# A change to a kernel

A Trainium2 kernel in raw Bass. Each change is traced through the code before it is run; then its result is given, and at the end why.

## The inputs

From the reference program:

~~~python
kernel_name = 'mk_conv_preact_d2_conv_nhwc64_85dc10'
_drawn_inputs = setup_inputs
def setup_inputs(seed: int = 0):
    np.random.seed(seed)
    _w = jnp.asarray
    def _rec_inputs():
        import jax
        import jax.numpy as jnp
        _gk = jax.random.key(seed)
        x = -0.000125 + 0.9999 * jax.random.normal(jax.random.fold_in(_gk, 1), (8, 256, 256, 64), jnp.float32)
        return x
    x = _rec_inputs()
    def _L0_conv_setup():
        import jax, jax.numpy as jnp
        import numpy as np
        MODES = 16
        DIMS = 2
        WIDTH = 64
        key = jax.random.key(seed)
        k1, k2, k3, k4 = jax.random.split(key, 4)
        scale = 1.0 / (np.sqrt(2.0) * WIDTH * WIDTH)
        bound = np.sqrt(1.0 / WIDTH)
        x = jax.random.normal(k1, (8, 256, 256, WIDTH), dtype=jnp.float32)
        conv = scale * jax.random.normal(k2, (2, MODES, MODES, WIDTH, WIDTH), dtype=jnp.float32)
        skip_kernel = jax.random.uniform(k3, (WIDTH, WIDTH), minval=-bound, maxval=bound, dtype=jnp.float32)
        skip_bias = jax.random.uniform(k4, (WIDTH,), minval=-bound, maxval=bound, dtype=jnp.float32)
        return {'x': x, 'conv': conv, 'skip_kernel': skip_kernel, 'skip_bias': skip_bias}
    _L0_conv_all = _L0_conv_setup()
    _L0_conv_in = {k: v for k, v in _L0_conv_all.items() if k in ('conv', 'skip_kernel', 'skip_bias', )}
    del _L0_conv_all
    def _L1_conv_setup():
        import jax, jax.numpy as jnp
        import numpy as np
        def _complex_matmul_2d(a, w):
            wr, wi = (w[..., 0], w[..., 1])
            ar, ai = (jnp.real(a), jnp.imag(a))
            out_r = jnp.einsum('bixy,ioxy->boxy', ar, wr) - jnp.einsum('bixy,ioxy->boxy', ai, wi)
            out_i = jnp.einsum('bixy,ioxy->boxy', ai, wr) + jnp.einsum('bixy,ioxy->boxy', ar, wi)
            return out_r + 1j * out_i
        key = jax.random.key(seed)
        ks = jax.random.split(key, 5)
        B, M, N, C, NM = (16, 256, 256, 64, 32)
        x = jax.random.normal(ks[0], (B, M, N, C), dtype=jnp.float32)
        fw_scale = 1.0 / (C * C) ** 0.5 * 0.5
        fw1 = jax.random.normal(ks[1], (C, C, NM, NM, 2), dtype=jnp.float32) * fw_scale
        fw2 = jax.random.normal(ks[2], (C, C, NM, NM, 2), dtype=jnp.float32) * fw_scale
        W = jax.random.normal(ks[3], (C, C), dtype=jnp.float32) * (1.0 / C ** 0.5)
        b = jnp.zeros((C,), dtype=jnp.float32)
        return {'x': x, 'fw1': fw1, 'fw2': fw2, 'W': W, 'b': b}
    _L1_conv_all = _L1_conv_setup()
    _L1_conv_in = {k: v for k, v in _L1_conv_all.items() if k in ('fw1', 'fw2', 'W', 'b', )}
    del _L1_conv_all
    return {
        "x": x,
        "L0_conv_conv": _L0_conv_in["conv"],
        "L0_conv_skip_kernel": _L0_conv_in["skip_kernel"],
        "L0_conv_skip_bias": _L0_conv_in["skip_bias"],
        "L1_conv_fw1": _L1_conv_in["fw1"],
        "L1_conv_fw2": _L1_conv_in["fw2"],
        "L1_conv_W": _L1_conv_in["W"],
        "L1_conv_b": _L1_conv_in["b"],
    }
def setup_inputs(seed=0):
    import zlib
    import numpy as np
    out = dict(_drawn_inputs(seed))
    spreads = {'L1_conv_b': (0.0, 0.1)}
    factors = {'L0_conv_conv': 200.0, 'L1_conv_fw1': 200.0, 'L1_conv_fw2': 200.0, 'L1_conv_W': 200.0}
    for name, (base, spread) in spreads.items():
        noise = np.random.default_rng([zlib.crc32(name.encode()), seed]).standard_normal(out[name].shape)
        drawn = base * np.exp(spread * noise) if base else spread * noise
        out[name] = jnp.asarray(drawn.astype(out[name].dtype))
    for name, factor in factors.items():
        out[name] = (out[name] * factor).astype(out[name].dtype)
    return out
~~~

## The kernel

This version passes the check below. Parts that the changes do not touch are left out, as marked.

~~~python
from contextlib import ExitStack
import numpy as np
import concourse.bass as bass
from concourse import mybir
F32 = mybir.dt.float32
F16 = mybir.dt.float16
ALU = mybir.AluOpType
ACT = mybir.ActivationFunctionType
AX = mybir.AxisListType
N = 256
C = 64
P = 128
# ... lines 13 to 20 left out
KC = 4
OH = C // 2
class Memory:
    def __init__(self, nc):
        self.nc, self.stack = nc, ExitStack()
    def sb(self, name, shape, dt=F32):
        return self.stack.enter_context(self.nc.sbuf_tensor(name, shape, dt))
    def ps(self, name, shape, dt=F32):
        return self.stack.enter_context(self.nc.psum_tensor(name, shape, dt))
# ... lines 30 to 35 left out
def load_constants(nc, pairs):
    with Memory(nc) as m:
        landed = m.sem("constants_landed")
        with nc.Block() as block:
            @block.sync
            def _(sp):
# ... lines 42 to 44 left out
def pass_1(nc, B, x, modes_x, gram, rows_dft, cols_dft, eye):
    with Memory(nc) as m:
# ... lines 47 to 49 left out
        turned = m.sb("rows_turned", [P, P, C])
        modes = m.sb("modes", [P, K1 // 2, 2 * K1])
        row_ps = [m.ps(f"row_ps{i}", [P, ROW_W, C]) for i in range(2)]
        gram_ps = m.ps("gram_ps", [P, 512])
        turn_ps = [m.ps(f"turn_ps{i}", [P, TURN_C, P]) for i in range(2)]
        mode_ps = [m.ps(f"mode_ps{i}", [P, K1 // 4, 2 * K1]) for i in range(2)]
        landed = [[m.sem(f"stage_landed{s}_{i}") for i in range(QUADS)] for s in range(2)]
# ... lines 57 to 80 left out
        def _(sp):
            with sp.Fori(0, B) as b:
                for t in range(STEPS):
                    for i in range(QUADS):
                        hh, blk = divmod(i, 2)
                        sp.wait_ge(low, (b * STEPS + t) * QUADS + i + 1)
                        sp.dma_start(
                            stage[t % 2][i][:, :, :],
                            x[bass.ds(b, 1), hh * P:(hh + 1) * P, blk * P + t * CW:blk * P + (t + 1) * CW, :]
# ... lines 90 to 93 left out
        def _(act):
# ... lines 95 to 106 left out
            def take_turn(b, s):
# ... lines 108 to 111 left out
                nc.scalar.activation(turned[:, :, c:c + TURN_C], turn_ps[0][:, :, :].rearrange("p c n -> p n c"),
# ... lines 113 to 118 left out
            def store_modes(b, last):
                act.wait_ge(modes_taken, 2 * b + 4)
                for q in range(2):
                    dst = modes_x[b:b + 1] if last else modes_x[bass.ds(b, 1), :, :, :, :]
# ... lines 123 to 154 left out
        def _(dve):
# ... lines 156 to 163 left out
            def split(b, t, i):
                dve.wait_ge(high, (b * STEPS + t) * QUADS + i + 1)
                v = parts[t % 2]
                nc.vector.tensor_tensor(v[:, i, :, C:2 * C], stage[t % 2][i][:, :, :], v[:, i, :, 0:C],
                                        ALU.subtract).then_inc(low, 1)
# ... lines 169 to 175 left out
            def take_turn(b, s):
# ... lines 177 to 180 left out
                nc.vector.tensor_copy(turned[:, :, c:c + TURN_C],
                                      turn_ps[1][:, :, :].rearrange("p c n -> p n c")).then_inc(turn_taken[1], 1)
            def take_gram(b):
                dve.wait_ge(parts_used, (b + 1) * STEPS + 2)
                nc.vector.tensor_copy(gram[:, bass.ds(b, 1), :].rearrange("p o c -> p (o c)"),
                                      gram_ps[:, 0:2 * C]).then_inc(gram_taken, 1)
            def take_modes(b):
                dve.wait_ge(modes_ready, 2 * b + 3)
                dve.wait_ge(modes_stored, 32 * b + 1)
                nc.vector.tensor_scalar(modes[:, K1 // 4:, :], mode_ps[1][:, :, :], 1 / 256, None,
                                        ALU.mult).then_inc(modes_taken, 1)
# ... lines 192 to 218 left out
        def _(pe):
            def row_products(b, t, half):
                pe.wait_ge(rows_taken[half], b * STEPS + t + 1)
                v = parts[t % 2]
                n = 0
                for hh in range(HALVES):
                    if half == 0:
                        pe.wait_ge(low, (b * STEPS + t) * QUADS + 2 * (hh + 1) + 2 * QUADS)
                    for p, q in ((0, 0), (0, 1), (1, 0)):
                        for blk in range(2):
                            last = nc.tensor.matmul(
                                row_ps[half][blk * C:(blk + 1) * C, :, :], rows_dft[:, hh, q, :],
                                v[:, 2 * hh + blk, half * ROW_W:(half + 1) * ROW_W, p * C:(p + 1) * C],
# ... lines 232 to 234 left out
            def gram_products(b, t, half):
                if t == 0 and half == 0:
                    pe.wait_ge(gram_taken, b + 1)
                for w in range(half * ROW_W, (half + 1) * ROW_W):
                    for hh in range(HALVES):
                        first = (t, w, hh) == (0, 0, 0)
                        final = (t, w, hh) == (STEPS - 1, CW - 1, HALVES - 1)
                        for blk in range(2):
                            col = parts[t % 2][:, 2 * hh + blk, w, :]
                            last = nc.tensor.matmul(gram_ps[blk * C:(blk + 1) * C, 0:2 * C], col[:, 0:C], col,
                                                    start=first, stop=final)
                if half == 1:
                    last.then_inc(parts_used, 1)
            def turn(b, parity, s):
# ... lines 249 to 251 left out
                for i in range(2):
                    pe.wait_ge(turn_taken[i], b * TURN_STEPS + s + 1)
                    for c in range(TURN_C):
                        last = nc.tensor.transpose(turn_ps[i][:, c, :],
                                                   rows[parity][:, (2 * s + i) * TURN_C + c, :], eye[:, :])
                    last.then_inc(turn_ready, 1)
            def columns(b, s):
# ... lines 259 to 261 left out
                for kp in range(s * KP_STEP, (s + 1) * KP_STEP):
# ... lines 263 to 266 left out
                    for blk in range(2):
                        for ri in range(2):
                            at = blk * C + ri * K1 + 2 * kp
                            last = nc.tensor.matmul(mode_ps[i][:, j, :],
                                                    turned[:, at:at + 2, :].rearrange("p k c -> p (k c)"),
# ... lines 272 to 275 left out
            def image(b, parity, lag, last):
                for t in range(STEPS):
                    for half in range(2):
                        row_products(b, t, half)
                        gram_products(b, t, half)
                        s = 2 * t + half
# ... lines 282 to 293 left out
def fw_chunk(fw, at, part):
    return fw.rearrange("i o x y r -> i o (x y r)")[:, part * OH:(part + 1) * OH, at:at + KC * 2 * K1]
def norm_0(nc, B, gram, apply, modes_x, planes_d, x1_modes, fw, fw_first, w):
    MODES = K0 * K0
    MC = 64
    MB = 32
    XB = 8
    xm = x1_modes
    with Memory(nc) as m:
# ... lines 303 to 310 left out
        A = m.sb("A", [P, B, C])
# ... lines 312 to 320 left out
        xm_parts = [m.sb(f"xm_parts{i}", [C, 2, 512], F16) for i in range(2)]
        plane_parts = m.sb("plane_parts", [B * K0, 3, 2, K0, C], F16)
        zeros = m.sb("zeros", [B * (K1 - K0), (ROWS - COS_0) * C], F16)
        ps_products = m.ps("ps_products", [P, 512])
        ps_small = m.ps("ps_small", [P, 512])
        ps_mix = [m.ps(f"ps_mix{i}", [P, 512]) for i in range(2)]
        ps_apply = [m.ps(f"ps_apply{i}", [P, 512]) for i in range(2)]
        ps_plane = [m.ps(f"ps_plane{i}", [P, XB, C]) for i in range(2)]
# ... lines 329 to 343 left out
        apply_ready = m.sem("apply_ready")
# ... lines 345 to 355 left out
        zeroed = m.sem("plane_zeroed")
# ... lines 357 to 361 left out
        BANKS = MODES // MB
# ... lines 363 to 372 left out
        def _(sp):
# ... lines 374 to 391 left out
                                     plane_parts[:, plane, part, first:, :].rearrange("p k c -> p (k c)"),
                                     ).then_inc(planes_stored, 16)
            for i in range(2):
                sp.wait_ge(x1_ready[i], B // 2)
            sp.wait_ge(planes_stored, 16 * 8)
            sp.wait_ge(fw_landed, 32)
        @block.gpsimd
# ... lines 399 to 407 stand in the diff
                                   zeros[:, :]).then_inc(zeros_stored, 16)
            for t in range(6):
                pool.wait_ge(plane_taken, 2 * (t + 1))
                high, low = plane_slots(t)
                nc.gpsimd.tensor_tensor(low, planes[t % 2][:, :, :], high, ALU.subtract).then_inc(plane_split, 1)
            pool.wait_ge(zeros_stored, 16 * 4)
        @block.scalar
        def _(act):
            for b in range(B):
                act.dma_start(xm[C:, b, 0:K0, :, :], modes_x[b, :, 0:K0]).then_inc(modes_landed, 16)
            for n in range(2):
# ... lines 419 to 426 left out
                def high(t):
                    nc.scalar.activation(xm_parts[t % 2][:, 0, :], piece(t), ACT.Copy, scale=1 / 16).then_inc(xm_high, 1)
# ... lines 429 to 431 left out
                for t in range(PIECES):
                    act.wait_ge(U_ready, t + 1)
                    nc.scalar.activation(piece(t), ps_apply[t % 2][0:C, :], ACT.Copy).then_inc(U_taken, 1)
# ... lines 435 to 443 left out
        def _(dve):
            count = [0]
            def step(ins):
                count[0] += 1
                ins.then_inc(chain, 1)
                dve.wait_ge(chain, count[0])
            def norm(n, rows):
                dve.wait_ge(means_ready, n + 1)
                step(nc.vector.tensor_copy(means[0:rows, :, :].rearrange("p s b -> p (s b)"), ps_small[0:rows, 0:2 * B]))
                step(nc.vector.tensor_tensor(var[0:rows, :], means[0:rows, 0, :], means[0:rows, 0, :], ALU.mult))
                step(nc.vector.tensor_tensor(var[0:rows, :], means[0:rows, 1, :], var[0:rows, :], ALU.subtract))
                nc.vector.tensor_scalar(var[0:rows, :], var[0:rows, :], 0.0, EPS, ALU.max, ALU.add).then_inc(var_ready, 1)
                dve.wait_ge(std_ready, n + 1)
                step(nc.vector.reciprocal(rstd[0:rows, :], std[0:rows, :]))
                step(nc.vector.tensor_tensor(std[0:rows, :], rstd[0:rows, :], rstd[0:rows, :], ALU.mult))
                step(nc.vector.tensor_tensor(std[0:rows, :], std[0:rows, :], var[0:rows, :], ALU.mult))
                step(nc.vector.tensor_scalar(std[0:rows, :], std[0:rows, :], -0.5, 1.5, ALU.mult, ALU.add))
                step(nc.vector.tensor_tensor(rstd[0:rows, :], rstd[0:rows, :], std[0:rows, :], ALU.mult))
                nc.vector.scalar_tensor_tensor(out=shift[0:rows, :], in0=means[0:rows, 0, :], scalar=-1.0,
                                               in1=rstd[0:rows, :], op0=ALU.mult, op1=ALU.mult).then_inc(shift_ready, 1)
                dve.wait_ge(shift_ready, n + 1)
            dve.wait_ge(products_ready, 1)
            step(nc.vector.tensor_copy(products[:, :, :].rearrange("p b c -> p (b c)"), ps_products[:, 0:B * C]))
            for b in range(B):
                ins = nc.vector.tensor_tensor(scratch[:, b, :], products[:, b, :], w["eye_twice"][:, :], ALU.mult)
            step(ins)
            step(nc.vector.tensor_reduce(sums[:, 1, :], scratch[:, :, :], AX.X, ALU.add))
            step(nc.vector.tensor_scalar(sums[:, 1, :], sums[:, 1, :], 1 / N / N, None, ALU.mult))
            dve.wait_ge(modes_landed, 32 * B)
            nc.vector.tensor_scalar(sums[:, 0, :], xm[:, :, 0, 0, 0], 1 / N, None, ALU.mult).then_inc(sums_ready, 1)
            norm(0, P)
            for b in range(B):
                ins = nc.vector.scalar_tensor_tensor(out=A[:, b, :], in0=w["skip"][:, :], scalar=rstd[:, b:b + 1],
                                                     in1=w["eye_twice"][:, :], op0=ALU.mult, op1=ALU.add)
            ins.then_inc(A_ready, 1)
            for b in range(B):
                for d in range(2):
                    rows = slice(d * C, (d + 1) * C)
                    for r in range(2):
                        src = xm[rows, b, 0:K0, r if d == 0 else 1 - r, 0:K0]
                        dst = mixed_in[rows, :, r, b].rearrange("p (x y) -> p x y", x=K0)
                        nc.vector.tensor_scalar(dst, src, rstd[rows, b:b + 1], -1.0 if (d, r) == (1, 0) else 1.0,
                                                ALU.mult, ALU.mult)
            dve.wait_ge(const_ready, 1)
            step(nc.vector.tensor_scalar(const[:, :], ps_small[0:C, 64:64 + B], w["skip_bias"][:, 0:1], float(N),
                                         ALU.add, ALU.mult))
            for d in range(2):
                rows = slice(d * C, (d + 1) * C)
                ins = nc.vector.scalar_tensor_tensor(out=mixed_in[rows, 0, d, :], in0=shift[rows, :], scalar=float(N),
# ... lines 493 to 506 stand in the diff
            for t in range(BANKS):
                for n in pieces_of(t):
                    dve.wait_ge(xm_high, n + 1)
                    v = xm_parts[n % 2]
                    nc.vector.scalar_tensor_tensor(out=v[:, 1, :], in0=piece(n), scalar=1 / 16, in1=v[:, 0, :],
                                                   op0=ALU.mult, op1=ALU.subtract).then_inc(xm_split, 1)
                dve.wait_ge(mix_ready, t + 1)
                for odd in range(2):
                    v = ps_mix[t % 2][odd * C:(odd + 1) * C, 0:MB * B].rearrange("p (k r b) -> p k r b", r=2, b=B)
                    for r in range(2):
                        for x0 in range(MB // K0):
                            modes = v[:, x0 * K0 // 2:(x0 + 1) * K0 // 2, r, :].rearrange("p k b -> p b k")
                            nc.vector.tensor_copy(S[:, r, t * MB // K0 + x0, :, odd::2], modes)
                            ins = nc.vector.tensor_scalar(S_weighted[:, r, t * MB // K0 + x0, :, odd::2], modes, 2.0, None,
                                                          ALU.mult)
                ins.then_inc(mix_taken, 1)
            dve.wait_ge(mix_taken, BANKS)
            step(nc.vector.tensor_tensor(S[:, 0, 0, :, 0], S[:, 0, 0, :, 0], const[:, :], ALU.add))
# ... lines 525 to 527 left out
            step(nc.vector.tensor_copy(S_weighted[:, :, :, :, 0], S[:, :, :, :, 0]))
            step(nc.vector.tensor_scalar(flat(S_real), flat(S_weighted), 0.5, None, ALU.mult))
            nc.vector.tensor_copy(S_real[:, 0, 0, :, 0], S[:, 0, 0, :, 0])
            step(nc.vector.memset(S_real[:, 1, 0, :, 0], 0.0))
            dve.wait_ge(U_taken, 4 * B)
            for b in range(B):
                for r in range(2):
                    ins = nc.vector.tensor_tensor(xm[0:C, b, 0:K0, r, 0:K0], xm[0:C, b, 0:K0, r, 0:K0],
                                                  S_real[:, r, :, b, :], ALU.add)
            step(ins)
            for b in range(B):
                for r in range(2):
                    ins = nc.vector.scalar_tensor_tensor(out=S_real[:, r, :, b, :], in0=xm[0:C, b, 0:K0, r, 0:K0],
                                                         scalar=2.0, in1=S_real[:, r, :, b, :], op0=ALU.mult,
                                                         op1=ALU.subtract)
            step(ins)
            step(nc.vector.tensor_tensor(flat(S_real), flat(S_real), flat(S_weighted), ALU.mult))
            step(nc.vector.tensor_reduce(cross_sum[:, :], S_real[:, :, :, :, :].rearrange("p r x b y -> p b (r x) y"),
                                         AX.XY, ALU.add))
            dve.wait_ge(square_ready, 1)
            step(nc.vector.tensor_tensor(cross_sum[:, :], cross_sum[:, :], ps_small[0:C, 128:128 + B], ALU.add))
            nc.vector.tensor_scalar(sums[0:C, 0, :], xm[0:C, :, 0, 0, 0], 1 / N, None, ALU.mult).then_inc(sums_ready, 1)
            nc.vector.tensor_scalar(sums[0:C, 1, :], cross_sum[:, :], 1 / N / N, None, ALU.mult).then_inc(sums_ready, 1)
            norm(1, C)
            nc.vector.scalar_tensor_tensor(out=xm[0:C, :, 0, 0, 0], in0=means[0:C, 0, :], scalar=float(-N),
                                           in1=xm[0:C, :, 0, 0, 0], op0=ALU.mult, op1=ALU.add).then_inc(centered, 1)
            dve.wait_ge(centered, 1)
            for b in range(0, B, 2):
                v = xm[0:C, b, :, :, :].rearrange("p x r y -> p (x r y)")
                nc.vector.tensor_scalar(v, v, rstd[0:C, b:b + 1], None, ALU.mult).then_inc(x1_ready[0], 1)
        @block.tensor
        def _(pe):
# ... lines 560 to 567 left out
            nc.tensor.matmul(ps_small[0:C, 64:64 + B], w["skip"][0:C, :], shift[0:C, :],
                             start=True, stop=True).then_inc(const_ready, 1)
            pe.wait_ge(A_ready, 1)
            for b in range(B):
                last = nc.tensor.matmul(ps_products[0:C, b * C:(b + 1) * C], products[0:C, b, :], A[0:C, b, :],
                                        start=True, stop=True)
            last.then_inc(GA_ready, 1)
# ... lines 575 to 586 stand in the diff
            for t in range(BANKS):
                k = t * MB // MC
                if t * MB % MC == 0:
                    pe.wait_ge(weights_landed[k % 2], 32 * (k // 2 + 1))
                if t >= 2:
                    pe.wait_ge(mix_taken, t - 1)
                for j in range(MB):
# ... lines 594 to 610 left out
            for t in range(6):
# ... lines 612 to 614 left out
                r, eye = ((0, "eye"), (1, "eye"), (0, "minus_eye"))[plane]
                for x in range(XB):
                    last = nc.tensor.matmul(ps_plane[t % 2][0:B * K0, x, :],
                                            S[:, r, q * XB + x, :, :].rearrange("c b y -> c (b y)"), w[eye][0:C, 0:C],
# ... lines 619 to 623 left out
def mixing_1(nc, B, x1_modes, fw, fw_first, mixed):
    SL = 2
    MG = K1 // 4
# ... lines 627 to 629 left out
    BANKS = 4
    TURN = 8
    with Memory(nc) as m:
# ... lines 633 to 636 left out
        ps = [m.ps(f"mix_ps{i}", [P, MG, 2 * OH]) for i in range(BANKS)]
        landed = [m.sem(f"fw_landed{i}") for i in range(SL)]
        zeroed = m.sem("zeroed")
# ... lines 640 to 657 left out
        def _(sp):
# ... lines 659 to 676 left out
        def _(act):
            def store(chunk):
                act.wait_ge(taken, (chunk + 1) * CHUNK_STEPS + BANKS)
                for k in range(KC):
                    t, x = divmod(chunk * KC + k, TURN)
                    at, q = K1 // TURN - (x > 0) - t, -x % TURN
                    for j in range(4):
                        act.dma_start(mixed[1, :, :, at, j * MG:(j + 1) * MG, q, :].rearrange("b r y w -> (b r) y w"),
# ... lines 685 to 695 left out
        def _(pool):
# ... lines 697 to 701 left out
            for i in range(KC):
                nc.gpsimd.memset(blocks[i][0:C, 1, :, :, :], 0.0).then_inc(zeroed, 1)
                place(i)
            nc.gpsimd.memset(zeros[:, :], 0.0).then_inc(zeroed, 1)
            pool.wait_ge(zeroed, KC + 1)
# ... lines 707 to 714 left out
        def _(pe):
            with pe.Fori(0, K1 // TURN) as t:
                for i in range(TURN // KC):
                    for part in range(PASSES):
                        n = i * PASSES + part
                        pe.wait_ge(landed[n % SL], 32 * (t * (TURN // KC * PASSES // SL) + n // SL + 1))
                        for k in range(KC):
                            step = n * KC + k
                            if part == 0:
                                pe.wait_ge(placed_0, t * TURN + i * KC + k + 1)
                                pe.wait_ge(placed_1, t * TURN + i * KC + k + 1)
                                if step < KC:
                                    pe.wait_ge(zeroed, k + 1)
                                    pe.wait_ge(zeroed_1, k + 1)
                            pe.wait_ge(taken, t * (TURN * PASSES) + step + 1)
                            for g in range(MG):
                                for j in range(4):
                                    y = MG * j + g
                                    last = nc.tensor.matmul(
                                        ps[step % BANKS][32 * j:32 * j + R, g, :],
# ... lines 735 to 738 left out
        def quadrants():
            return [slice(32 * j, 32 * j + R) for j in range(4)] if R < 32 else [slice(0, P)]
        @block.vector
        def _(dve):
# ... lines 743 to 752 left out
            for chunk in range(CHUNKS_1):
# ... lines 754 to 757 left out
                for part in range(PASSES):
                    for k in range(KC):
                        step = part * KC + k
                        dve.wait_ge(ready, chunk * CHUNK_STEPS + step + 1)
                        for rows in quadrants():
                            last = nc.vector.tensor_copy(out[i][rows, :, k, part * 2 * OH:(part + 1) * 2 * OH],
                                                         ps[step % BANKS][rows, :, :])
# ... lines 765 to 771 left out
S1 = slice(2, P, 4)
C1_AGAIN = slice(3, P, 4)
C0 = slice(0, P, 8)
S0 = slice(1, P - 8, 8)
C1_FIRST = P - 7
def spread(j, n):
    return slice(j, j + 8 * (n - 1) + 1, 8)
PARTS_IN = 8
def relay_part(nc, D, by_channel, n):
    part = slice(n * C // PARTS_IN, (n + 1) * C // PARTS_IN)
    v = by_channel[:, part, :]
# ... lines 783 to 789 left out
def project_1(nc, B, mixed, planes_d, w, D, by_channel, planes_landed, planes_turned):
    Q = K1 // 4 + 1
    STEP = 3
# ... lines 793 to 796 left out
    with Memory(nc) as m:
# ... lines 798 to 800 left out
        turned = [m.sb(f"turned{i}", [P, STEP, P]) for i in range(2)]
        out = [m.sb(f"project_out{i}", [P, 2, 2, 2, Q, C], F16) for i in range(2)]
        ps_turn = [m.ps(f"ps_turn{i}", [P, STEP, P]) for i in range(2)]
        ps_out = [m.ps(f"ps_out{i}", [P, STEP, 2, C]) for i in range(4)]
# ... lines 805 to 843 left out
        def _(sp):
# ... lines 845 to 854 left out
        def _(pool):
            for b in range(B):
# ... lines 857 to 861 left out
                if 2 <= b < 2 + PARTS_IN // 2:
                    for n in range(2 * (b - 2), 2 * (b - 1)):
                        relay_part(nc, D, by_channel, n).then_inc(planes_turned, 1)
# ... lines 865 to 867 left out
        def _(dve):
            def combine(b):
# ... lines 870 to 873 left out
                for f in range(2):
                    nc.vector.tensor_tensor(T[f][:, :, 0, :], v[:, f, 0, :, :, 0], v[:, f, 1, :, :, 1],
                                            ALU.subtract).then_inc(combined, 1)
                    nc.vector.tensor_tensor(T[f][:, :, 1, :], v[:, f, 0, :, :, 1], v[:, f, 1, :, :, 0],
                                            ALU.add).then_inc(combined, 1)
            def add_up(b):
# ... lines 880 to 882 left out
                for h, op in enumerate((ALU.add, ALU.subtract)):
# ... lines 884 to 892 left out
            for b in range(B):
                for s in range(STEPS):
# ... lines 895 to 897 left out
                    for g in range(2):
                        last = nc.vector.scalar_tensor_tensor(out=low[:, g], in0=ps_out[n % 4][:, :, g, :],
                                                              scalar=PROJECT_SCALE, in1=high[:, g], op0=ALU.mult,
                                                              op1=ALU.subtract)
# ... lines 902 to 907 left out
        def _(pe):
            def turn(n):
# ... lines 910 to 914 left out
                for j in range(STEP):
                    h, q = divmod(s * STEP + j, Q)
                    last = nc.tensor.transpose(ps_turn[n % 2][:, j, :],
                                               GH[b % 2][:, q, h, :, :].rearrange("p r c -> p (r c)"), w["eye"][:, :])
                last.then_inc(turn_ready, 1)
            turn(0)
            for n in range(B * STEPS):
# ... lines 922 to 926 left out
                for j in range(STEP):
                    h = (n % STEPS * STEP + j) // Q
                    first = n % STEPS == 0 and j == 0
                    last = nc.tensor.matmul(ps_out[n % 4][:, j, :, :].rearrange("p a c -> p (a c)"),
                                            turned[n % 2][:, j, :], w["project"][:, h, :], start=True, stop=not first)
                    if first:
                        nc.tensor.matmul(ps_out[n % 4][:, 0, 0, :], w["eye"][0:1, :], w["bias_n"][0:1, :],
# ... lines 934 to 936 left out
        def _(act):
            def take_turn(n):
# ... lines 939 to 941 left out
                nc.scalar.activation(turned[n % 2][:, :, :], ps_turn[n % 2][:, :, :], ACT.Copy).then_inc(turn_taken, 1)
# ... lines 943 to 960 left out
WB = 128
BLOCKS = N // WB
COPIES = 7
W2 = 32
UW = 8
UNITS = W2 // UW
CHUNKS = HALVES * N // W2
U = CHUNKS * UNITS
UB = U // BLOCKS
X_SLOTS = 4
Y_SLOTS = 4
GC = 4
GROUPS_2 = C // GC
LAST_TABLES = ("eye", "waves_w", "waves_h1", "waves_h0")
TURN_GROUPS = 2
PARTS_2 = GROUPS_2 // TURN_GROUPS
TILE_SHAPE = [P, WB // UW, C, UW]
def pass_2(nc, B, x, y, apply, planes, w, D, by_channel, planes_landed, planes_turned):
    with Memory(nc) as m:
        high_tile = [m.sb(f"high_tile{t}", TILE_SHAPE, F16) for t in range(BLOCKS)]
        low_tile = [m.sb(f"low_tile{t}", TILE_SHAPE, F16) for t in range(BLOCKS)]
        tile_0 = [m.sb(f"tile_0{t}", TILE_SHAPE, F16) for t in range(BLOCKS)]
        x_in = [m.sb(f"x_in{i}", [P, W2, C]) for i in range(X_SLOTS)]
        turned = [m.sb(f"x_turned{i}", [P, 2, UW // 2, P], F16) for i in range(2)]
        relu = [m.sb(f"relu{i}", [P, UW, C]) for i in range(2)]
# ... lines 986 to 992 stand in the diff
        col_high = m.sem("col_high")
        col_taken = m.sem("col_taken")
        tiles_filled = m.sem("tiles_filled")
        x_landed = [m.sem(f"x_landed{i}") for i in range(X_SLOTS)]
        turn_ready = m.sem("x_turn_ready")
        turn_high = m.sem("x_turn_high")
        turn_split = m.sem("x_turn_split")
        wave_ready = m.sem("wave_ready")
        relu_ready = m.sem("relu_ready")
        y_ready = m.sem("y_ready")
        y_done = m.sem("y_done")
        y_stored = [m.sem(f"y_stored{i}") for i in range(Y_SLOTS)]
        block = m.stack.enter_context(nc.Block())
        def chunk_at(ch):
            return ch // HALVES, ch % HALVES
# ... lines 1008 to 1010 left out
        def group_number(b, t, g):
            return (b * BLOCKS + t) * GROUPS_2 + g
        @block.sync
        def _(sp):
            def load(b, ch):
                wq, hh = chunk_at(ch)
                sp.wait_ge(turn_ready, (b * CHUNKS + ch + 1) * UNITS)
                sp.dma_start(x_in[ch % X_SLOTS][:, :, :],
                             x[bass.ds(b, 1), hh * P:(hh + 1) * P, wq * W2:(wq + 1) * W2, :]
                             .rearrange("o h w c -> h (o w) c")).then_inc(x_landed[ch % X_SLOTS], 16)
            def load_planes(b):
                v = planes[bass.ds(b, 1)].rearrange("o q g y k c -> (o q g y) k c")
                sp.wait_ge(planes_turned, PARTS_2 * b)
                sp.dma_start(D[:, :, :], v).then_inc(planes_landed, 16)
            def fill_tiles(b, t):
                sp.wait_ge(col_taken, group_number(b, t, GROUPS_2 - 1) + 3)
                high, low, zero = high_tile[t], low_tile[t], tile_0[t]
                for dst, src in ((low[C1_AGAIN], high[S1]),
                                 (zero[spread(0, K0)], high[C0]), (zero[spread(1, K0 - 1)], high[S0]),
                                 (zero[spread(2, K0)], low[C0]), (zero[spread(3, K0 - 1)], low[S0]),
                                 (zero[spread(4, K0 - 1)], high[spread(8, K0 - 1)]), (zero[spread(5, K0 - 1)], high[S0])):
                    sp.dma_start(dst, src).then_inc(tiles_filled, 16)
            def image(b, last):
                for ch in range(CHUNKS):
                    wq, hh = chunk_at(ch)
                    sp.wait_ge(y_done, b * U + (ch + 1) * UNITS + 2)
                    sp.dma_start(y[bass.ds(b, 1), hh * P:(hh + 1) * P, wq * W2:(wq + 1) * W2, :]
                                 .rearrange("o h w c -> h (o w) c"),
                                 y_out[ch % Y_SLOTS][:, :, :]).then_inc(y_stored[ch % Y_SLOTS], 16)
                    if ch + X_SLOTS < CHUNKS:
                        load(b, ch + X_SLOTS)
                    elif not last:
                        load(b + 1, ch + X_SLOTS - CHUNKS)
                    if (ch + 1) * UNITS == GROUPS_2:
# ... lines 1045 to 1047 left out
                    if (ch + 1) * UNITS == UB + GROUPS_2 and not last:
                        fill_tiles(b + 1, 0)
            for i in range(Y_SLOTS):
                sp.sem_inc(y_stored[i], 1)
            for n in range(X_SLOTS):
                load(0, n)
            sp.wait_ge(tiles_cleared, BLOCKS)
            fill_tiles(0, 0)
            for b in range(B):
                image(b, b == B - 1)
            for i in range(Y_SLOTS):
                sp.wait_ge(y_stored[i], 16 * B * CHUNKS // Y_SLOTS + 1)
        def columns_of(v, g):
            return v[:, :, g * GC:(g + 1) * GC, :].rearrange("p k c w -> p k (c w)")
        def column_bank(g):
            return ps_col[g % 2][:, :, :, :].rearrange("p k c w -> p k (c w)")
        @block.gpsimd
        def _(pool):
            for t in range(BLOCKS):
                nc.gpsimd.memset(tile_0[t][:, :, :, :], 0.0).then_inc(tiles_cleared, 1)
            for b in range(1, B):
                pool.wait_ge(planes_landed, 16 * (b + 1))
                pool.wait_ge(col_ready, group_number(b - 1, BLOCKS - 1, GROUPS_2 - 1) + 1)
                for n in range(PARTS_2):
                    relay_part(nc, D, by_channel, n).then_inc(planes_turned, 1)
        @block.scalar
        def _(act):
            def columns(b, t, g):
                act.wait_ge(col_ready, group_number(b, t, g) + 1)
                nc.scalar.activation(columns_of(high_tile[t], g), column_bank(g), ACT.Copy, scale=1 / 16).then_inc(col_high, 1)
            def split(b, u):
                act.wait_ge(turn_ready, b * U + u + 1 + X_SLOTS * UNITS)
                act.wait_ge(y_ready, b * U + u + 1)
                nc.scalar.activation(turned[u % 2][:, 0, :, :], ps_turn[u % 2][:, :, :], ACT.Copy).then_inc(turn_high, 1)
            def image(b, last):
                for u in range(U):
                    if u + 1 < U:
                        split(b, u + 1)
                    elif not last:
                        split(b + 1, 0)
                    act.wait_ge(wave_ready, b * U + u + 1)
                    act.wait_ge(y_done, b * U + u + 1)
                    nc.scalar.activation(relu[u % 2][:, :, :], ps_wave[u % 2][:, :, :].rearrange("p c w -> p w c"), ACT.Relu,
                                         scale=1 / 16).then_inc(relu_ready, 1)
                    if group_of(u):
                        ahead, t, g = group_of(u)
                        if not ahead:
                            columns(b, t, g)
                        elif not last:
                            columns(b + 1, t, g)
            act.sem_inc(relu_ready, 2)
            for g in range(GROUPS_2):
                columns(0, 0, g)
# ... lines 1101 to 1104 left out
        def _(dve):
            dve.sem_inc(col_taken, 2)
            dve.sem_inc(turn_split, 2)
            dve.sem_inc(y_done, 2)
            def columns(b, t, g):
                dve.wait_ge(col_high, group_number(b, t, g) + 1)
                nc.vector.scalar_tensor_tensor(out=columns_of(low_tile[t], g), in0=column_bank(g),
                                               scalar=1 / 16, in1=columns_of(high_tile[t], g),
                                               op0=ALU.mult, op1=ALU.subtract).then_inc(col_taken, 1)
            def split(b, u):
                dve.wait_ge(turn_high, b * U + u + 1)
                v = turned[u % 2]
                nc.vector.tensor_tensor(v[:, 1, :, :], ps_turn[u % 2][:, :, :], v[:, 0, :, :],
                                        ALU.subtract).then_inc(turn_split, 1)
            def image(b, last):
                for u in range(U):
                    if u + 1 < U:
# ... lines 1122 to 1124 left out
                    ch, j = divmod(u, UNITS)
                    if group_of(u):
                        ahead, t, g = group_of(u)
                        if not ahead:
                            columns(b, t, g)
                        elif not last:
                            columns(b + 1, t, g)
                    if j == 0:
# ... lines 1133 to 1141 stand in the diff
            split(0, 0)
            for b in range(B):
                image(b, b == B - 1)
        @block.tensor
        def _(pe):
            pe.sem_inc(turn_ready, X_SLOTS * UNITS)
            pe.sem_inc(y_ready, 2)
            def turn(b, u):
                ch, j = divmod(u, UNITS)
                if j == 0:
# ... lines 1152 to 1160 stand in the diff
                if t == 0 and g % TURN_GROUPS == 0:
                    pe.wait_ge(planes_turned, PARTS_2 * b + g // TURN_GROUPS + 1)
                for c in range(GC):
                    for q in range(2):
                        last = nc.tensor.matmul(ps_col[g % 2][:, :, c, :], by_channel[:, g * GC + c, :],
                                                w["waves_w"][:, q, t * WB:(t + 1) * WB], start=(q == 0), stop=(q == 1))
                last.then_inc(col_ready, 1)
            def image(b, last):
                for u in range(U):
                    ch, j = divmod(u, UNITS)
                    wq, hh = chunk_at(ch)
                    t = u // UB
                    w0 = wq * W2 + j * UW - t * WB
                    high, low, zero = (v[t][:, w0 // UW, :, :] for v in (high_tile, low_tile, tile_0))
                    if u + 1 < U:
                        turn(b, u + 1)
                    elif not last:
                        turn(b + 1, 0)
                    if u % UB == 0:
                        pe.wait_ge(tiles_filled, 16 * COPIES * (b * BLOCKS + t + 1))
                    pe.wait_ge(relu_ready, b * U + u + 1)
                    for q, v in enumerate((high, low)):
                        mm = nc.tensor.matmul(ps_wave[u % 2][:, :, :], w["waves_h1"][:, hh, q, :], v,
# ... lines 1184 to 1190 stand in the diff
                            columns(b, tt, g)
                        elif not last:
                            columns(b + 1, tt, g)
# ... lines 1194 to 1203 stand in the diff
            turn(0, 0)
            for b in range(B):
                image(b, b == B - 1)
def dft_constants():
    def parts(a):
        hi = a.astype(np.float16)
# ... lines 1210 to 1233 left out
    t["waves_h1"] = e
# ... lines 1235 to 1239 left out
    t["waves_h0"] = e
    eye = np.eye(P, dtype=np.float32)
    t["eye"] = eye
    t["minus_eye"] = -eye[:C, :C]
    t["eye_twice"] = np.concatenate([eye[:C, :C]] * 2, 0)
# ... lines 1245 to 1250 left out
def prepare(nc, w):
    with Memory(nc) as m:
        done = m.sem("prepared")
        block = m.stack.enter_context(nc.Block())
        @block.vector
        def _(dve):
            project, re, im = w["project"], slice(0, C), slice(C, 2 * C)
            nc.vector.memset(project[:, :, :], 0.0).then_inc(done, 1)
            nc.vector.tensor_scalar(w["bias_n"][:, :], w["bias"][:, :], N / PROJECT_SCALE, None, ALU.mult).then_inc(done, 1)
            dve.wait_ge(done, 2)
            for h, rows, cols in ((0, re, re), (0, im, im), (1, im, re)):
                nc.vector.tensor_tensor(project[rows, h, cols], w["W"][rows, :], w["eye"][rows, rows],
                                        ALU.add).then_inc(done, 1)
            dve.wait_ge(done, 5)
            nc.vector.tensor_scalar(project[re, 1, im], project[re, 0, re], -1.0, None, ALU.mult).then_inc(done, 1)
def two_fourier_layers(nc, x, conv, skip_kernel, skip_bias, fw1, fw2, W, bias, y, tables):
    B = x.shape[0]
    scratch = {}
    for name, shape, dt in (("modes_x", (B, C, K1, 2, K1), F32), ("planes", (B, 2, 2, K1, ROWS, C), F16),
# ... lines 1270 to 1276 stand in the diff
        early = m.stack.enter_context(ExitStack())
        first = early.enter_context(Memory(nc))
        for name, t in tables.items():
            if name not in LAST_TABLES:
                w[name] = first.sb(f"c_{name}", list(t.shape), t.dtype)
        loads = [(w[name][:], tables[name]) for name in tables]
        for name, shape in (("skip", [P, C]), ("skip_bias", [C, 1])):
# ... lines 1284 to 1293 left out
        pass_1(nc, B, x, scratch["modes_x"], gram, w["rows_dft"], w["cols_dft"], w["eye"])
        with Memory(nc) as mm:
            x1_modes = mm.sb("x1_modes", [P, B, K1, 2, K1])
            fw_first = mm.sb("fw_first", [P, OH, KC, 2 * K1])
            norm_0(nc, B, gram, apply, scratch["modes_x"], scratch["planes"], x1_modes, (fw1, fw2), fw_first, w)
            mixing_1(nc, B, x1_modes, (fw1, fw2), fw_first, scratch["mixed"])
        early.close()
        relayed = (m.sb("planes_in", [P, ROWS, C], F16), m.sb("by_channel", [P, C, P], F16),
                   m.sem("planes_landed"), m.sem("planes_turned"))
        project_1(nc, B, scratch["mixed"], scratch["planes"], w, *relayed)
        pass_2(nc, B, x, y, apply, scratch["planes"], w, *relayed)
# ... lines 1305 to 1320 left out
~~~

## The check

Each version is built for the chip and then run in the instruction-level simulator with its race detector on. The run must end, and the outputs must be finite and agree with the reference within bounds. A version can fail by a data race, a semaphore race, a deadlock, NaN or inf, wrong values, a read of memory that it has not written, or a refusal by the build. The simulator fills memory that was never written with NaN and refuses most reads of bytes that still belong to an earlier tile.

## Change 1, to the kernel above

~~~diff
--- before.py
+++ after.py
@@ -399,9 +399,6 @@
         def _(pool):
             nc.gpsimd.memset(zeros[:, :], 0.0).then_inc(zeroed, 1)
             pool.wait_ge(zeroed, 1)
-            for d, other in ((slice(0, C), 1), (slice(C, P), 0)):
-                nc.gpsimd.memset(apply[d, :, :, :, other], 0.0).then_inc(zeroed, 1)
-            pool.wait_ge(zeroed, 3)
             for part in range(2):
                 for g in range(2):
                     pool.dma_start(planes_d[:, part, g, K0:K1, COS_0:ROWS, :].rearrange("b y k c -> b y (k c)"),
@@ -493,14 +490,9 @@
                                                      in1=mixed_in[rows, 0, d, :], op0=ALU.mult, op1=ALU.add)
                 step(ins)
             dve.sem_inc(input_ready, 1)
-            halves = [slice(0, C), slice(C, P)]
-            for j, d in enumerate(halves):
-                ins = nc.vector.tensor_scalar(apply[d, :, 0, :, j], A[d, :, :], 16.0, None, ALU.mult)
-            step(ins)
-            for j, d in enumerate(halves):
-                nc.vector.scalar_tensor_tensor(out=apply[d, :, 1, :, j], in0=A[d, :, :], scalar=16.0,
-                                               in1=apply[d, :, 0, :, j], op0=ALU.mult,
-                                               op1=ALU.subtract).then_inc(apply_ready, 1)
+            step(nc.vector.tensor_scalar(apply[:, :, 0, :], A[:, :, :], 16.0, None, ALU.mult))
+            nc.vector.scalar_tensor_tensor(out=apply[:, :, 1, :], in0=A[:, :, :], scalar=16.0, in1=apply[:, :, 0, :],
+                                           op0=ALU.mult, op1=ALU.subtract).then_inc(apply_ready, 1)
             dve.wait_ge(GA_ready, 1)
             nc.vector.tensor_tensor(scratch[0:C, :, :].rearrange("p b c -> p (b c)"), ps_products[0:C, 0:B * C],
                                     A[0:C, :, :].rearrange("p b c -> p (b c)"), ALU.mult).then_inc(AGA_ready, 1)
@@ -575,12 +567,12 @@
             def apply_to_modes(t):
                 b = t // 4
                 if t == 0:
-                    pe.wait_ge(apply_ready, 2)
+                    pe.wait_ge(apply_ready, 1)
                 if t >= 2:
                     pe.wait_ge(U_taken, t - 1)
                 pe.wait_ge(xm_split, t + 1)
                 for n, (p, q) in enumerate(((0, 0), (0, 1), (1, 0))):
-                    last = nc.tensor.matmul(ps_apply[t % 2][0:C, :], apply[0:C, b, q, :, 0], xm_parts[t % 2][:, p, :],
+                    last = nc.tensor.matmul(ps_apply[t % 2][0:C, :], apply[0:C, b, q, :], xm_parts[t % 2][:, p, :],
                                             start=(n == 0), stop=(n == 2))
                 last.then_inc(U_ready, 1)
             pe.wait_ge(input_ready, 1)
@@ -986,7 +978,7 @@
         y_out = [m.sb(f"y_out{i}", [P, W2, C]) for i in range(Y_SLOTS)]
         ps_col = [m.ps(f"ps_col{i}", [P, WB // UW, GC, UW]) for i in range(2)]
         ps_turn = [m.ps(f"ps_xt{i}", [P, UW // 2, P]) for i in range(2)]
-        ps_y = [m.ps(f"ps_y{i}", [P, C, UW]) for i in range(2)]
+        ps_y = m.ps("ps_y", [P, 2, 2, UW // 2, C])
         ps_wave = [m.ps(f"ps_wave{i}", [P, C, UW]) for i in range(2)]
         tiles_cleared = m.sem("tiles_cleared")
         col_ready = m.sem("col_ready")
@@ -1133,9 +1125,11 @@
                         dve.wait_ge(y_stored[ch % Y_SLOTS], b * (16 * CHUNKS // Y_SLOTS) + 16 * (ch // Y_SLOTS) + 1)
                     dve.wait_ge(relu_ready, b * U + u + 3)
                     dve.wait_ge(y_ready, b * U + u + 3)
-                    nc.vector.scalar_tensor_tensor(out=y_out[ch % Y_SLOTS][:, j * UW:(j + 1) * UW, :],
-                                                   in0=ps_y[u % 2][:, :, :].rearrange("p c w -> p w c"), scalar=1 / 16,
-                                                   in1=relu[u % 2][:, :, :],
+                    nc.vector.scalar_tensor_tensor(out=y_out[ch % Y_SLOTS][:, j * UW:(j + 1) * UW, :]
+                                                   .rearrange("p (e k) c -> p e (k c)", e=2),
+                                                   in0=ps_y[:, :, u % 2, :, :].rearrange("p e k c -> p e (k c)"),
+                                                   scalar=1 / 16,
+                                                   in1=relu[u % 2][:, :, :].rearrange("p (e k) c -> p e (k c)", e=2),
                                                    op0=ALU.mult, op1=ALU.add).then_inc(y_done, 1)
             for g in range(GROUPS_2):
                 columns(0, 0, g)
@@ -1152,9 +1146,9 @@
                     pe.wait_ge(x_landed[ch % X_SLOTS], 16 * (b * (CHUNKS // X_SLOTS) + ch // X_SLOTS + 1))
                 pe.wait_ge(turn_split, b * U + u + 1)
                 for k in range(UW // 2):
-                    at = j * UW + 2 * k
-                    last = nc.tensor.transpose(ps_turn[u % 2][:, k, :], x_in[ch % X_SLOTS][:, at:at + 2, :]
-                                               .rearrange("p w c -> p (w c)"), w["eye"][:, :])
+                    at = j * UW + k
+                    last = nc.tensor.transpose(ps_turn[u % 2][:, k, :], x_in[ch % X_SLOTS][:, at:at + UW // 2 + 1:UW // 2, :],
+                                               w["eye"][:, :])
                 last.then_inc(turn_ready, 1)
             def columns(b, t, g):
                 pe.wait_ge(col_taken, group_number(b, t, g) + 1)
@@ -1184,7 +1178,9 @@
                                               start=(q == 0), stop=(q == 1))
                     mm.then_inc(wave_ready, 1)
                     pe.wait_ge(y_done, b * U + u + 1)
-                    nc.tensor.matmul(ps_y[u % 2][:, :, :], w["waves_h0"][:, hh, :], zero, start=True, stop=False)
+                    for e in range(2):
+                        nc.tensor.matmul(ps_y[:, e, u % 2, :, :].rearrange("p k c -> p c k"), w["waves_h0"][:, hh, :],
+                                         zero[:, :, e * UW // 2:(e + 1) * UW // 2], start=True, stop=False)
                     if group_of(u):
                         ahead, tt, g = group_of(u)
                         if not ahead:
@@ -1194,10 +1190,11 @@
                     pe.wait_ge(turn_split, b * U + u + 3)
                     for k in range(UW // 2):
                         for n, (p, q) in enumerate(((0, 0), (0, 1), (1, 0))):
-                            mm = nc.tensor.matmul(
-                                ps_y[u % 2][:, :, 2 * k:2 * k + 2], turned[u % 2][:, p, k, :],
-                                apply[:, bass.ds(b, 1), q, :, :].rearrange("p o c w -> p (o c) w"),
-                                start=False, stop=(n == 2 and k == UW // 2 - 1))
+                            for e in range(2):
+                                half = slice(e * C, (e + 1) * C)
+                                mm = nc.tensor.matmul(ps_y[:, e, u % 2, k, :], turned[u % 2][half, p, k, :],
+                                                      apply[half, b, q, :], start=False,
+                                                      stop=(n == 2 and k == UW // 2 - 1))
                     mm.then_inc(y_ready, 1)
             for g in range(GROUPS_2):
                 columns(0, 0, g)
@@ -1270,7 +1267,7 @@
                             ("mixed", (2, B, 2, K1 // 8 + 1, K1, 8, 2 * C), F32)):
         scratch[name] = nc.dram_tensor(name, shape, dt, kind="Internal").ap()
     with Memory(nc) as m:
-        apply = m.sb("apply", [P, B, 2, C, 2], F16)
+        apply = m.sb("apply", [P, B, 2, C], F16)
         w = {name: m.sb(f"c_{name}", list(tables[name].shape), tables[name].dtype) for name in LAST_TABLES}
         for name, shape in (("W", [P, C]), ("project", [P, 2, 2 * C]), ("bias", [1, C]), ("bias_n", [1, C])):
             w[name] = m.sb(f"w_{name}", shape)
~~~

### Trace

1. The diff, hunk by hunk.
   - norm_0, Pool: the two memsets of `apply[..., other]` and `wait_ge(zeroed, 3)` go.
   - norm_0, DVE: `apply` high and low parts are each written by one instruction over 128 partitions; `apply_ready` rises by 1.
   - norm_0, PE: the wait on `apply_ready` becomes 1; lhsT becomes `apply[0:C, b, q, :]`.
   - pass_2: two `ps_y{i}` tiles of `[P, C, UW]` become one `ps_y` of `[P, 2, 2, UW // 2, C]`.
   - pass_2, DVE: the output instruction reads `ps_y[:, :, u % 2, :, :]` and views `y_out` and `relu` as (e, k c).
   - pass_2, PE turn: column pairs become (k, k+4) through a stepped slice.
   - pass_2, PE: the `zero` matmul splits into two over e.
   - pass_2, PE: each apply product splits into two K=64 matmuls on partition halves.
   - `apply` shrinks to `[P, B, 2, C]`.

2. Removed zeroing of `apply`. Is any byte now read unwritten? The new shape has no "other" column. `apply[:, :, 0, :]` and `apply[:, :, 1, :]` cover all of `[P, B, 2, C]`. A is written on all 128 partitions from `w["skip"]` and `w["eye_twice"]`, both `[P, C]`. The removed wait 3 counted one zeros memset plus the two removed ones; `pool.wait_ge(zeroed, 1)` still guards the zeros DMA. Other users of that semaphore, if any, are in left-out lines.

3. DVE order in norm_0. The high part runs through `step`, which waits on `chain`, before the low part reads it. The low part increments `apply_ready` to 1 and PE waits for 1. The high part precedes it behind its own wait, so both are complete. Shapes: `A[:, :, :]` is [128, B, 64], as is `apply[:, :, 0, :]`. Consistent.

4. The modes product: lhsT `apply[0:C, b, q, :]` is [64, 64] with unit step, and rhs `xm_parts[:, p, :]` is [64, 512]. Same values as before, from the old column 0 of the lower half.

5. Column pairing in `turn`. With `at = j*8 + k`, the slice `at:at+5:4` names at and at+4. The largest is j=3, k=3: at=27, stop 32 = W2, in bounds. After the transpose, partitions 0-63 hold the channels of column k and 64-127 those of column k+4. The operand stays three-dimensional, [P, 2, 64]; the engine takes partitions from dim 0 and the rest are element steps, which is a legal pattern. Whether the builder's `transpose` accepts the shape is not visible here, so a small refusal risk remains.

6. Apply products. `turned[u % 2][64:128, p, k, :]` and `apply[64:128, b, q, :]` both start at partition 64, and the output is [128, 64] at `ps_y[:, 1, u % 2, k, :]`. That is column 4+k, which matches the pairing. The halves of `apply` hold the same matrix, since `eye_twice` repeats; `skip`'s second-half load is in left-out lines, but the old block-diagonal form used it too. `b` is a Python integer in `for b in range(B)`, so the plain index is legal.

7. Zero-tile matmuls. The output `p k c -> p c k` has shape [128, 64, 4], and the moving operand `zero[:, :, e*4:(e+1)*4]` is [128, 64, 4]. The order (c, k) agrees on both sides. Width is 256, under 512. DVE reads (e, k c) and relu is [P, 8, 64], viewed as e=2, k=4, c=64, so the output columns agree.

8. Banks of `ps_y`. Strides in fp32 elements: c 1, k 64, slot 256, e 512. One e takes 512 fp32 = 2048 bytes, a whole bank. ps_col (2 × 512) and ps_turn (2 × 512) are whole banks, so `ps_y` keeps bank alignment, and 2+2+2+2 = 8 banks fit. The two row tiles e=0 and e=1 go to different banks, so the row-tile rule holds. But each bank now contains slot 0 (bytes 0-1023) and slot 1 (bytes 1024-2047). Before, each slot had a bank of its own.

9. Does `start=True` damage accumulation? It clears bits over the whole bank, so unit u+1's start clears slot u's bits. In PE program order, all twelve products per e of unit u precede the zero matmuls of u+1, and matmuls complete in order. Slot u's data is not cleared and receives no further add. The sums are right.

10. Can PE write one slot while DVE reads the other in the same bank? DVE's output u waits `relu_ready, b*U+u+3` and `y_ready, b*U+u+3`. PE's zero matmul waits `y_done, b*U+u+1`, and y_done starts at 2 from `dve.sem_inc(y_done, 2)`.
    - u=0: waits 1, passes.
    - u=1: waits 2, met by the initial value with no output done. It writes slot 1 of both banks. DVE's output 0 becomes ready once y_ready is 3, after PE's products of unit 0, and reads slot 0 of both banks.
    - u=2: waits 3, so output 0 is done, but output 1 may be reading slot 1 while slot 0 is written.
    - Last, u=U-1: waits (b+1)*U, so U-2 outputs of this image are done and output U-2 may be running.

11. Does some other wait order output u-1 before PE's writes of u? PE waits `relu_ready, b*U+u+1`: from a start of 2, that shows relus only up to u-2. `turn(b, u+1)` waits `turn_split, b*U+u+2`, giving splits up to u-1. The products wait `turn_split, b*U+u+3`, giving split u; DVE issues split u inside image step u-1, before output u-1 on its queue. `columns` waits for `col_taken` at group+1 from a start of 2, leaving the two latest groups open, and in DVE's step the group copy also precedes the output. No wait reaches output u-1. ACT's `split` waits on `y_ready` and `turn_ready`, which are PE's own semaphores, and its relu u waits `y_done, b*U+u+1`, again output u-2.

12. Meaning of the overlap. The Trainium skill's PSUM page says a TensorE write and a VectorE read in one bank × quadrant at once raise `PSUM_COLLISION`, even at disjoint columns, and that guarding goes by bank rather than address. Both accesses cover all 128 partitions, hence every quadrant. The byte ranges are disjoint, so this is a bank conflict and not an overwrite. The old two-tile form was safe with the same wait distance because u and u-1 were in different banks.

13. Is overlap likely in time? Output u-1 starts once products u-1 finish. PE then runs turn(u+1), wave(u), and zero and products of u while DVE may first finish a column copy before output u-1. The output reads 512 elements per lane from PSUM, about half a microsecond or more. PE runs ahead by a whole unit, so overlap over hundreds of units is very probable, and the lack of ordering holds in any case.

14. Weighing. Indexing, values and space close; the three-dimensional transpose operand is a minor build risk. The fault met first is expected to be the shared bank: DVE's read of slot (u-1)%2 against PE's writes of slot u%2, from u=1 onward, with `y_done` allowing one unanswered output. The forecast is a PSUM bank conflict reported as a race.

Verdict before the run: it fails with a data race (chance of passing: 12 in 100).

### Result

The version was refused by the build.

~~~text
AssertionError: matmul: the stationary operand (lhsT) lowers to [[2048, 128], [256, 2], [1, 64]], which must be a [K, M] pattern with exactly one free dimension (got 3 dims including the partition dim); slice or rearrange lhsT so its free dims merge (the compiler back end: "RHS AP can only have one free dimension")
  line 1301, in two_fourier_layers: pass_2(nc, B, x, y, apply, scratch["planes"], w, *relayed)
  line 1139, in pass_2: @block.tensor
  line 1201, in _: turn(0, 0)
  line 1150, in turn: last = nc.tensor.transpose(ps_turn[u % 2][:, k, :], x_in[ch % X_SLOTS][:, at:at + UW // 2 + 1:UW // 2, :],
~~~

## Trying a fix

The build refuses `transpose` in `turn`, whose input is the stationary operand. `x_in` rows hold W2 * C = 2048 elements; the stepped slice takes two columns UW // 2 = 4 apart, hence [256, 2] over [1, 64]. As 256 is not 64, the two free dimensions cannot merge. The changed `at:at + UW // 2 + 1:UW // 2` set this off. A repair can supply adjacent columns (step 64, merging into 128) or separate transposes. Adjacent columns keep four transposes; then e is column parity, which the `zero` matmuls and the output instruction must follow. The other printed stationary operands of the change merge. The patch also closes the bank sharing of steps 8 to 12: PE must wait for output u-1 before writing `ps_y`.

~~~diff
--- before.py
+++ after.py
@@ -1126,10 +1126,10 @@
                     dve.wait_ge(relu_ready, b * U + u + 3)
                     dve.wait_ge(y_ready, b * U + u + 3)
-                    nc.vector.scalar_tensor_tensor(out=y_out[ch % Y_SLOTS][:, j * UW:(j + 1) * UW, :]
-                                                   .rearrange("p (e k) c -> p e (k c)", e=2),
-                                                   in0=ps_y[:, :, u % 2, :, :].rearrange("p e k c -> p e (k c)"),
-                                                   scalar=1 / 16,
-                                                   in1=relu[u % 2][:, :, :].rearrange("p (e k) c -> p e (k c)", e=2),
-                                                   op0=ALU.mult, op1=ALU.add).then_inc(y_done, 1)
+                    for e in range(2):
+                        ins = nc.vector.scalar_tensor_tensor(out=y_out[ch % Y_SLOTS][:, j * UW + e:(j + 1) * UW:2, :],
+                                                             in0=ps_y[:, e, u % 2, :, :], scalar=1 / 16,
+                                                             in1=relu[u % 2][:, e::2, :],
+                                                             op0=ALU.mult, op1=ALU.add)
+                    ins.then_inc(y_done, 1)
             for g in range(GROUPS_2):
                 columns(0, 0, g)
@@ -1147,7 +1147,7 @@
                 pe.wait_ge(turn_split, b * U + u + 1)
                 for k in range(UW // 2):
-                    at = j * UW + k
-                    last = nc.tensor.transpose(ps_turn[u % 2][:, k, :], x_in[ch % X_SLOTS][:, at:at + UW // 2 + 1:UW // 2, :],
-                                               w["eye"][:, :])
+                    at = j * UW + 2 * k
+                    last = nc.tensor.transpose(ps_turn[u % 2][:, k, :], x_in[ch % X_SLOTS][:, at:at + 2, :]
+                                               .rearrange("p w c -> p (w c)"), w["eye"][:, :])
                 last.then_inc(turn_ready, 1)
             def columns(b, t, g):
@@ -1178,8 +1178,9 @@
                                               start=(q == 0), stop=(q == 1))
                     mm.then_inc(wave_ready, 1)
-                    pe.wait_ge(y_done, b * U + u + 1)
+                    pe.wait_ge(y_done, b * U + u + 2)
                     for e in range(2):
                         nc.tensor.matmul(ps_y[:, e, u % 2, :, :].rearrange("p k c -> p c k"), w["waves_h0"][:, hh, :],
-                                         zero[:, :, e * UW // 2:(e + 1) * UW // 2], start=True, stop=False)
+                                         zero.rearrange("p c (k e) -> p e c k", e=2)[:, e, :, :],
+                                         start=True, stop=False)
                     if group_of(u):
                         ahead, tt, g = group_of(u)
~~~

Columns 2k and 2k+1 merge into one free dimension of 128, and every user of e now names column 2k+e. The new PE wait, counted from the initial 2, demands output u-1; that output needs only PE work issued before the wait, so no cycle shows in the printed lines. Two output instructions share one increment on the later, as elsewhere on DVE. Bank space is unchanged. Risks are the left-out lines and the half-array matmuls, not yet built. Chance of passing: 80 in 100.

The patched version passed the check.

The run confirms the patched version under the check; it was not run on a chip. The patch cures the refusal. It gives up the (k, k+4) pairing, the single output instruction, and the overlap of PE's `ps_y` writes with output u-1. No run tested the longer `y_done` wait alone, and no run shows the bank conflict. The patch does not end the bank sharing, as the try puts it: both slots still lie in each bank, and the longer wait keeps PE's writes after DVE's read of output u-1.

## Why change 1 failed

The deciding rule comes from the message: the stationary operand needs exactly one free dimension, and for `transpose` that operand is the data. Equal element counts do not help, and no `rearrange` can merge two columns that are not neighbours.

Before the change, `at:at + 2` with `p w c -> p (w c)` took neighbouring columns and made one run of 128. The new PSUM tile has no part in the refusal.

On a chip. The build refuses this version, so no program exists and nothing reaches a chip.

The trace in hindsight. Step 5 went wrong. It stated that "the operand stays three-dimensional, [P, 2, 64]", then called it "a legal pattern" on the general rule that partitions come from dim 0. That rule does not cover the narrower limit on the stationary operand. The two steps were never formed, and the old `rearrange("p w c -> p (w c)")` was not asked why it stood there. Steps 5 and 14 kept only a minor build risk, and step 14 ranked a fault of the running program above one that is met while the instructions are being built.

Steps 8 to 12 count correctly: two slots share each 2048-byte bank, and no wait reaches output u-1. The refused version never ran, so the forecast of a reported race stayed untested. The patched version changes the pairing and lengthens the `y_done` wait together, so its pass does not show whether the check would have reported that conflict.

To carry over. When a change re-slices the stationary operand of a matmul or the data operand of a TensorE transpose, write its free [step, count] pairs and check that they merge into one; a stepped choice of columns ahead of a contiguous inner run does not.
